# A change to a kernel

A Trainium2 kernel in Tile. Each change is traced through the code before it is run; then its result is given, and at the end why.

## The inputs

From the reference program:

~~~python
kernel_name = 'mk_perceiver_d2_seqx_r2_80a6e5'
~~~

The reference program's inputs, by name, type and shape:

~~~text
x: float32 [8, 64, 512]
ctx_1024: float32 [8, 1601, 512]
L0_xattn_Wq: float32 [512, 512]
L0_xattn_bq: float32 [512]
L0_xattn_Wk: float32 [512, 512]
L0_xattn_bk: float32 [512]
L0_xattn_Wv: float32 [512, 512]
L0_xattn_bv: float32 [512]
L0_xattn_Wo: float32 [512, 512]
L0_xattn_bo: float32 [512]
L0_attn_W_qkva: float32 [1536, 512]
L0_attn_gamma: float32 [512]
L0_ffn_router_w: float32 [512, 8]
L0_ffn_router_b: float32 [8]
L0_ffn_expert_w: float32 [8, 512, 512]
L0_ffn_expert_b: float32 [8, 512]
L1_xattn_Wk: float32 [512, 512]
L1_xattn_Wv: float32 [512, 512]
L1_xattn_bv: float32 [512]
L1_xattn_Wq: float32 [512, 512]
L1_xattn_bq: float32 [512]
L1_xattn_Wo: float32 [512, 512]
L1_xattn_bo: float32 [512]
L1_attn_Wq: float32 [512, 512]
L1_attn_bq: float32 [512]
L1_attn_Wl: float32 [512, 128]
L1_attn_bl: float32 [128]
L1_attn_Wk: float32 [128, 512]
L1_attn_bk: float32 [512]
L1_attn_Wv: float32 [128, 512]
L1_attn_bv: float32 [512]
L1_attn_Wo: float32 [512, 512]
L1_attn_bo: float32 [512]
L1_ffn_in_proj_w: float32 [1536, 512]
L1_ffn_in_proj_b: float32 [1536]
L1_ffn_out_proj_w: float32 [512, 512]
L1_ffn_out_proj_b: float32 [512]
L1_ffn_ln1_g: float32 [512]
L1_ffn_ln1_b: float32 [512]
L1_ffn_ln2_g: float32 [512]
L1_ffn_ln2_b: float32 [512]
L1_ffn_wg: float32 [512, 8]
L1_ffn_w1: float32 [8, 512, 2048]
L1_ffn_b1: float32 [8, 2048]
L1_ffn_w2: float32 [8, 2048, 512]
L1_ffn_b2: float32 [8, 512]
~~~

## The kernel

This version passes the check below. Parts that the changes do not touch are left out, as marked.

~~~python
from contextlib import ExitStack
import concourse.bass as bass
import concourse.tile as tile
from concourse import mybir
from concourse.bass import ts
from concourse.masks import make_identity
from concourse._compat import with_exitstack
F32 = mybir.dt.float32
AF = mybir.ActivationFunctionType
ALU = mybir.AluOpType
AX = mybir.AxisListType
PSUM = bass.MemoryType.PSUM
B, S, D = 8, 64, 512
NT = 4
# ... lines 15 to 20 stand in the diff
COLS = {}
_n = 0
for _name, _w in [
    ("L0_xattn_bq", 4), ("L0_xattn_bk", 4), ("L0_xattn_bv", 4), ("L0_attn_gamma", 4),
    ("L1_xattn_bq", 4), ("L1_xattn_bv", 4), ("L1_attn_bq", 4), ("L1_attn_bl", 1),
    ("L1_attn_bk", 4), ("L1_attn_bv", 4), ("L1_ffn_in_proj_b", 12), ("L1_ffn_b1", 128),
]:
    COLS[_name] = (_n, _n + _w)
    _n += _w
NCOLS = _n
ROWS = ["L0_xattn_bo", "L1_xattn_bo", "L1_attn_bo", "L1_attn_bv", "L1_ffn_out_proj_b",
        "L1_ffn_ln1_g", "L1_ffn_ln1_b", "L1_ffn_ln2_g", "L1_ffn_ln2_b"]
CMASK, CTRI, CONE, CIOTA, NCST = 0, 128, 256, 384, 896
@with_exitstack
def perceiver_kernel(ctx: ExitStack, tc: tile.TileContext, a: dict, out: bass.AP):
    nc = tc.nc
    const = ctx.enter_context(tc.tile_pool(name="const", bufs=1))
    small = ctx.enter_context(tc.tile_pool(name="small", bufs=4))
    pools = {}
    count = [0]
    def name(s):
        count[0] += 1
        return f"{s}_{count[0]}"
    def ps(tag, shape=(128, 512), bufs=None):
        n = name(tag)
        return pools["psum"].tile(list(shape), F32, tag=tag, name=n, bufs=bufs)
    def sm(shape, tag, bufs=None):
        return small.tile(list(shape), F32, tag=tag, name=name(tag), bufs=bufs)
    x = const.tile([128, NT, D], F32, tag="x", name="x")
    cols = const.tile([128, NCOLS], F32, tag="cols", name="cols")
    nc.sync.dma_start(cols, a["cols"])
    ident = const.tile([128, 128], F32, tag="ident", name="ident")
    make_identity(nc, ident)
    def col(nm, i=0):
        c = COLS[nm][0] + i
        return cols[:, c : c + 1]
    def load_w(pool, tag, src, bufs=None):
# ... lines 58 to 61 left out
    def load_row(pool, nm):
        r = pool.tile([128, D], F32, tag="row_" + nm, name=name("row_" + nm))
        nc.sync.dma_start(r, a["rows"][ROWS.index(nm)].partition_broadcast(128))
# ... lines 65 to 67 left out
    def rsqrt(dst, var):
        nc.gpsimd.tensor_scalar_add(dst, var, 1e-5)
        nc.gpsimd.tensor_tensor(dst, dst, half[:, 0:1], ALU.pow)
    def layer_norm(dst, src, g=None, b=None):
        st = sm([128, 6], "ln_st")
        nc.vector.bn_stats(st, src)
        mv = sm([128, 2], "ln_mv")
        nc.vector.bn_aggr(mv, st)
        rs = sm([128, 1], "ln_rs")
        rsqrt(rs, mv[:, 1:2])
        nc.vector.tensor_scalar(dst, src, mv[:, 0:1], rs, ALU.subtract, ALU.mult)
        if g is not None:
            nc.vector.tensor_mul(dst, dst, g)
            nc.vector.tensor_add(dst, dst, b)
    def transpose_rows(dst, src, scale=None, permute=False):
        for c in range(DC):
            p = ps("pt")
            for t in range(NT):
                nc.tensor.transpose(p[:, ts(t, 128)], src[:, t, ts(c, 128)], ident)
# ... lines 87 to 91 left out
            elif scale is not None:
                nc.vector.tensor_scalar_mul(dst[:, c, :], p, col(scale, c))
            elif c % 2:
                nc.scalar.copy(dst[:, c, :], p)
            else:
                nc.vector.tensor_copy(dst[:, c, :], p)
    def mm_T(p, w, off, xT):
        nk = xT.shape[1]
        for c in range(nk):
            nc.tensor.matmul(p, w[c][:, off : off + 128], xT[:, c, :], start=(c == 0), stop=(c == nk - 1))
    def linear_T(dst, w, xT, bias=None, boff=0, off0=0):
        for e in range(DC):
            p = ps("pp")
            mm_T(p, w, off0 + e * 128, xT)
            if bias is None:
# ... lines 107 to 109 left out
    def mm_rows(p, xT, t, w):
        nk = xT.shape[1]
        for c in range(nk):
            nc.tensor.matmul(p, xT[:, c, ts(t, 128)], w[c], start=(c == 0), stop=(c == nk - 1))
    def evac_max(s, c, n, p, mx, i):
        nc.vector.tensor_scalar(
            s[:, c : c + n], p[:, :n], 1.0, None, ALU.mult, ALU.max, accum_out=mx[:, i : i + 1]
        )
    def softmax_exp(s, mx, scale):
        m = sm([128, 1], "sx_m")
        nc.vector.reduce_max(m, mx, axis=AX.X)
        nm = sm([128, 1], "sx_nm")
        nc.vector.tensor_scalar_mul(nm, m, -scale)
        rs = sm([128, 1], "sx_rs")
        nc.scalar.activation(s, s, AF.Exp, bias=nm, scale=scale, accum_out=rs)
        rr = sm([128, 1], "sx_rr")
        nc.vector.reciprocal(rr, rs)
        return rr
    def transpose_probs(dst, s):
        for g in range(4):
            blocks = SB[4 * g : 4 * g + 4]
            p = ps("pt")
            for i, (s0, n) in enumerate(blocks):
                nc.tensor.transpose(p[:n, ts(i, 128)], s[:, s0 : s0 + n], ident)
# ... lines 134 to 136 left out
            if g % 2:
                nc.scalar.copy(o, p[:n, : k * 128])
            else:
                nc.vector.tensor_copy(o, p[:n, : k * 128])
    def small_softmax(v, groups, n, scale):
        m = sm([128, groups], "ss_m")
        nc.vector.reduce_max(m, v, axis=AX.X)
        nc.vector.tensor_sub(v, v, m.unsqueeze(2).to_broadcast([128, groups, n]))
        nc.scalar.activation(v, v, AF.Exp, scale=scale)
        r = sm([128, groups], "ss_r")
# ... lines 147 to 165 stand in the diff
    def transpose_small(dst, src):
        p = ps("pt")
        nc.tensor.transpose(p[:, :128], src.rearrange("p t e -> p (t e)"), ident)
        for t in range(NT):
            nc.vector.tensor_copy(dst[:, ts(t, 128)], p[32 * t : 32 * t + E, :128])
    def chunks(p):
        return p.rearrange("p (c t) -> p c t", c=DC)
    def scan_tile(t, w, tile_, bank):
        st = sm([128, 6], "ln_st")
        nc.vector.bn_stats(st, x[:, t, :])
        mv = sm([128, 2], "ln_mv")
        nc.vector.bn_aggr(mv, st)
        rs = sm([128, 1], "ln_rs")
        rsqrt(rs, mv[:, 1:2])
        nrm = sm([128, 1], "nrm", 2)
        nc.gpsimd.tensor_scalar(nrm, mv[:, 1:2], rs, rs, ALU.mult, ALU.mult)
        nc.gpsimd.tensor_scalar(nrm, nrm, float(D), 1e-24, ALU.mult, ALU.max)
        nc.gpsimd.tensor_tensor(nrm, nrm, half[:, 0:1], ALU.pow)
        nc.gpsimd.tensor_scalar(nrm, nrm, rs, float(D) ** 0.5, ALU.mult, ALU.mult)
        xn = tile_("xn")
        nc.vector.tensor_scalar(xn, x[:, t, :], mv[:, 0:1], nrm, ALU.subtract, ALU.mult)
        p = bank()
        for c in range(DC):
            nc.tensor.transpose(p[:, ts(c, 128)], xn[:, ts(c, 128)], ident)
        xnT = tile_("xnT")
        g0 = COLS["L0_attn_gamma"][0]
        nc.vector.tensor_mul(
            chunks(xnT), chunks(p), cols[:, g0 : g0 + DC].unsqueeze(2).to_broadcast([128, DC, 128])
        )
        def proj(i):
            p = bank()
            for e in range(DC):
                for c in range(DC):
                    nc.tensor.matmul(
                        p[:, ts(e, 128)], w[i][c][:, ts(e, 128)], xnT[:, ts(c, 128)], start=(c == 0), stop=(c == 3)
                    )
            return p
        g = tile_("g")
        nc.scalar.activation(g, proj(2), AF.Exp, scale=-1.0)
        nc.vector.tensor_scalar_add(g, g, 1.0)
        nc.vector.reciprocal(g, g)
        nc.gpsimd.memset(g.rearrange("p (s l) -> p s l", l=S)[:, :, 0:1], 0.0)
        y = tile_("y")
        nc.vector.tensor_tensor_scan(y, g, proj(1), 0.0, ALU.mult, ALU.add)
        nc.vector.tensor_mul(y, y, proj(0))
        p = bank()
# ... lines 212 to 217 stand in the diff
        kvp = st.enter_context(tc.tile_pool(name="kvp", bufs=4))
        scale = 32.0 ** -0.5
        pc = {}
        kT, kTt = {}, {}
        vU, vT = {}, {}
        tails = {}
        wk = xp.tile([128, DC, D], F32, tag="k", name="k")
        wv = xp.tile([128, DC, D], F32, tag="v", name="v")
        T = {nm: xp.tile([128, 4, 2, 256], F32, tag="T" + nm, name="T" + nm) for nm in "kv"}
        qT = xp.tile([128, DC, D], F32, tag="qT", name="qT")
# ... lines 228 to 230 left out
        def col2(nm, i):
            c = COLS[nm][0] + i
            return cols[:, c : c + 2]
        def piece():
            return kvp.tile([128, 2, 256], F32, tag="pc", name=name("pc"), bufs=11)
        def load_unit(b, u, between=None):
            A = {}
            for i, j in ((0, 0), (0, 1), (1, 0), (1, 1)):
                t = piece()
# ... lines 240 to 244 left out
                if between:
                    between.pop(0)()
            S = [piece() for _ in range(4)]
# ... lines 248 to 257 left out
        def load_kv(nm, w, j):
            nc.sync.dma_start(
                w[:, 2 * j : 2 * j + 2, :], a["L0_xattn_W" + nm][256 * j : 256 * j + 256].rearrange("(c p) e -> p c e", p=128)
            )
        def combine(nm, w):
            B_ = {(i, j): w[:, 2 * i : 2 * i + 2, ts(j, 256)] for i in range(2) for j in range(2)}
            t = T[nm]
# ... lines 265 to 268 left out
            W[nm] = (B_[0, 0], B_[1, 0], B_[1, 1], t[:, 3], t[:, 0], t[:, 1], t[:, 2])
        def winograd(mm, first, mid, put):
            s1 = first(mm(0))
            put(0, 0, mm(1), s1)
            u2 = mid(mm(5), s1, False)
            v5 = mid(mm(4), u2, True)
            put(0, 1, mm(2), v5)
            p7 = mm(6)
            put(1, 1, p7, v5)
            u3 = mid(p7, u2, False)
            put(1, 0, mm(3), u3)
        def temp():
            return kvp.tile([128, 512], F32, tag="tm", name=name("tm"), bufs=3)
        def project_k(b, u):
# ... lines 283 to 285 left out
            def mm(i):
                p = ps("pp", bufs=3)
                for e in range(2):
                    for d in range(2):
                        nc.tensor.matmul(
                            p[:, ts(e, 256)], Wk[i][:, d, ts(e, 128)], A[i][:, d, :], start=(d == 0), stop=(d == 1)
                        )
                return p
            def first(p):
# ... lines 295 to 300 left out
            def mid(p, s, more):
                t = temp()
                if more:
                    for e in range(2):
                        nc.vector.scalar_tensor_tensor(
                            t[:, ts(e, 256)], p[:, ts(e, 256)], dbk[:, e : e + 1], s[:, ts(e, 256)], ALU.add, ALU.add
# ... lines 307 to 316 left out
        def project_v(b, u):
# ... lines 318 to 321 left out
            def mm(i):
                p = ps("pp", bufs=3)
                for k in range(2):
                    for d in range(2):
                        nc.tensor.matmul(
                            p[:, ts(k, 256)], A[i][:, d, ts(k, 128)], Wv[i][:, d, :], start=(d == 0), stop=(d == 1)
                        )
                return p
            def first(p):
# ... lines 331 to 346 left out
                p = ps("pp", bufs=3)
# ... lines 348 to 358 left out
            p = ps("pp", bufs=3)
# ... lines 360 to 368 left out
        def scores(b, ec):
# ... lines 370 to 372 left out
                p = ps("psc", (128, 2, 512))
# ... lines 374 to 383 left out
            nm = sm([128, 2], "sx_nm")
            nc.vector.tensor_scalar_mul(nm, m, -scale)
            rs = sm([128, 2], "sx_rs")
# ... lines 387 to 393 left out
        def attend(b, ec, s, rs, pa, rq):
            for g in range(7):
# ... lines 396 to 398 left out
                p = ps("pt", (128, 2, 2, 128), 2)
# ... lines 400 to 408 left out
                for j in range(len(kts)):
                    k = 2 * g + j
                    for i in range(2):
                        nc.tensor.matmul(
                            pa[64 * i : 64 * i + 64, ec, :], values(b, k, 128 * ec + 64 * i),
                            pT[:n, j, i, :], start=(k == 0), stop=(k == 12),
                        )
            rr = sm([128, 2], "sx_rr")
            nc.vector.reciprocal(rr, rs)
# ... lines 418 to 423 left out
        def keep(b, pa, oU):
            for h in range(4):
                o = oU[32 * h : 32 * h + 32, :, ts(b % 2, 64)]
                v = pa[32 * h : 32 * h + 32, :, ts(h % 2, 64)]
                if h % 2:
                    nc.scalar.copy(o, v)
                else:
                    nc.vector.tensor_copy(o, v)
        def project_o(t, oU, rq):
            wo = []
            for e in range(DC):
                w = piece().rearrange("p a b -> p (a b)") if t < NT - 1 else last_wo[e]
                if t < NT - 1:
                    nc.sync.dma_start(w, a["L0_xattn_Wo"][ts(e, 128), :])
                wo.append(w)
            p = ps("pt", bufs=2)
            for e in range(DC):
                nc.tensor.transpose(p[:, ts(e, 128)], oU[:, e, :], ident)
            o = xq.tile([128, D], F32, tag="oX", name=name("o"), bufs=2)
            nc.vector.tensor_mul(
                o.rearrange("p (h d) -> p h d", h=16), p.rearrange("p (h d) -> p h d", h=16),
                rq.unsqueeze(2).to_broadcast([128, 16, 32]),
            )
            p = ps("pt", bufs=2)
            for e in range(DC):
                nc.tensor.transpose(p[:, ts(e, 128)], o[:, ts(e, 128)], ident)
            oT = xq.tile([128, DC, 128], F32, tag="oX", name=name("oT"), bufs=2)
            for e in range(DC):
                nc.vector.tensor_scalar_add(oT[:, e, :], p[:, ts(e, 128)], col("L0_xattn_bv", e))
            p = ps("pt", bufs=2)
# ... lines 454 to 456 left out
        with tc.tile_pool(name="qp", bufs=1) as qp:
            load_kv("k", wk, 0)
            load_unit(0, 0, [lambda: load_kv("k", wk, 1)] + 3 * [lambda: None])
# ... lines 460 to 462 left out
            wq = load_w(qp, "wq", a["L0_xattn_Wq"])
            load_unit(0, 1)
            bo = load_row(qp, "L0_xattn_bo")
# ... lines 466 to 468 left out
            xn = qp.tile([128, NT, D], F32, tag="xn", name="xn")
            xnT = qp.tile([128, DC, D], F32, tag="xnT", name="xnT")
            combine("k", wk)
# ... lines 472 to 475 left out
            for t in range(NT):
                layer_norm(xn[:, t, :], x[:, t, :])
                nc.gpsimd.tensor_add(x[:, t, :], x[:, t, :], bo)
            for c in range(DC):
                p = ps("pt", bufs=2)
                for t in range(NT):
                    nc.tensor.transpose(p[:, ts(t, 128)], xn[:, t, ts(c, 128)], ident)
                if c % 2:
                    nc.scalar.copy(xnT[:, c, :], p)
                else:
                    nc.vector.tensor_copy(xnT[:, c, :], p)
            for e in range(DC):
                p = ps("pt", bufs=2)
                mm_T(p, [wq[:, c, :] for c in range(DC)], e * 128, xnT)
                nc.scalar.activation(qT[:, e, :], p, AF.Identity, bias=col("L0_xattn_bq", e))
        xq = st.enter_context(tc.tile_pool(name="xq", bufs=1))
        queries(0)
        project_k(0, 1)
        tail_k(0)
        project_v(0, 1)
        load_unit(0, 2)
        project_k(0, 2)
        nxt = scores(0, 0)
        tail_v(0)
        project_v(0, 2)
# ... lines 501 to 506 stand in the diff
                        if i in (1, 2):
                            w = [piece().rearrange("p a b -> p (a b)") for _ in range(2)]
                        else:
                            w = kvp.tile([128, 2, D], F32, tag="vU", name=name("wl"), bufs=10)
                            w = [w[:, 0, :], w[:, 1, :]]
                        for k in range(2):
# ... lines 513 to 518 stand in the diff
            more = b + 1 < B
            if more:
                queries(b + 1)
                load_unit(b + 1, 0)
            pa = ps("pa", (128, DC, 128))
            for ec in range(DC):
                cur = nxt
                if ec < 3:
# ... lines 527 to 539 left out
                        if b % 2:
                            load_tail((b + 1) // 2)
                            tail_k((b + 1) // 2)
                        tail_v(b + 1)
                        nxt = scores(b + 1, 0)
                attend(b, ec, *cur, pa, rq)
                if more and ec == 3:
                    project_v(b + 1, 2)
# ... lines 548 to 555 stand in the diff
    rings = [wp]
    def ring_tile():
        r = rings.pop(0)
        rings.append(r)
        return r.tile([128, 2, D], F32, tag="w", name=name("w"))
    def weights(src):
        w = []
        for j in range(2):
            t = ring_tile()
            nc.sync.dma_start(t, src[256 * j : 256 * j + 256, :].rearrange("(c p) e -> p c e", p=128))
            w += [t[:, 0, :], t[:, 1, :]]
# ... lines 567 to 630 stand in the diff
        nc.tensor.matmul(p, w, m, start=start, stop=stop)
        n = m.free_size()
        clock[0] += share * max(2 * 0.85 * n, 230.0)
    def flip(p, v):
        nc.tensor.transpose(p, v, ident)
        clock[0] += 137.0
    class Event:
        at = None
        def set(self, later=0.0):
            self.at = clock[0] + later
    def interleave(threads):
        live = [[0.0, depth, th] for depth, th in threads]
        def ready(r):
            if isinstance(r[0], Event):
                return 1e12 if r[0].at is None else r[0].at
# ... lines 646 to 656 left out
    def row(nm, pool=None, bufs=3):
        r = (pool or md).tile([128, D], F32, tag="row", name=name("row"), bufs=bufs)
        nc.sync.dma_start(r, a["rows"][ROWS.index(nm)].partition_broadcast(128))
        return r
    def t1(nm):
        return ml.tile([128, D], F32, tag="t1", name=name(nm), bufs=6)
    def t2(nm):
        return md.tile([128, D], F32, tag="t2", name=name(nm), bufs=14)
    def resident(nm, src):
        w = ml.tile([128, src.shape[0] // 128, src.shape[1]], F32, tag=nm, name=nm, bufs=1)
        nc.sync.dma_start(w, src.rearrange("(c p) e -> p c e", p=128))
        return w
    def proj_tile(p, w, xT):
        nk = len(w)
        for e in range(DC):
            for c in range(nk):
                mm(p[:, ts(e, 128)], w[c][:, ts(e, 128)], xT[:, ts(c, 128)], c == 0, c == nk - 1)
    def rows_tile(p, w, xT):
        for c in range(DC):
            mm(p, xT[:, ts(c, 128)], w[c], c == 0, c == 3)
    def add_cols(dst, p, nm, k=0):
        c0 = COLS[nm][0] + k
        nc.vector.tensor_add(
            chunks(dst), chunks(p), cols[:, c0 : c0 + DC].unsqueeze(2).to_broadcast([128, DC, 128])
        )
    def split(w):
        return [w[:, c, :] for c in range(w.shape[1])]
    def flip_tile(v):
        p = ps("pt")
        for c in range(DC):
            flip(p[:, ts(c, 128)], v[:, ts(c, 128)])
        return p
    COPY, NORM, SOFT, SMALL = 1000.0, 4300.0, 3500.0, 5400.0
    x_in = [Event() for _ in range(NT)]
    q_in = [Event() for _ in range(2)]
    s_in = [Event() for _ in range(NT)]
    x_mid = [Event() for _ in range(NT)]
# ... lines 694 to 717 stand in the diff
            xT1.append(big("xT1"))
            qT1.append(big("qT1"))
            qkT.append(big("qkT"))
        for t in (2 * h, 2 * h + 1):
            yield x_in[t]
            nc.scalar.copy(xT1[0][:, :, ts(t, 128)], chunks(flip_tile(xns[t])))
        yield COPY
        r = ts(h, 256)
        for src, w, dst in ((xT1[0], wq, qT1[0]), (qT1[0], wk, qkT[0])):
            for e2 in range(2):
                p = ps("pp")
                for e in (2 * e2, 2 * e2 + 1):
                    o = p[:, ts(e % 2, 256)]
                    for c in range(DC):
                        mm(o, w[c][:, ts(e, 128)], src[:, c, r], c == 0, c == 3)
                for e in (2 * e2, 2 * e2 + 1):
                    o = p[:, ts(e % 2, 256)]
                    if dst is qT1[0]:
# ... lines 736 to 738 left out
                yield 0.0
            yield COPY
        q_in[h].set()
    scale = 512.0 ** -0.5
    def scores1(bp):
        yield q_in[bp // 2]
        s = ml.tile([128, SK], F32, tag="s", name=name("s"))
        mx = sm([128, 4], "mx")
        for c, (c0, n) in enumerate(CH):
            if clock[0] < held[0]:
                yield held[0] - clock[0]
            p = ps("psc")
            if c < 3:
                kts = []
                for h in range(2):
                    k = []
                    for j in range(2):
# ... lines 756 to 759 left out
                        k += split(kt)
                    kts.append(k)
            else:
                kt = ml.tile([128, 2, DC, n], F32, tag="ct", name=name("ct"))
# ... lines 764 to 768 left out
            for d in range(DC):
                for h in range(2):
                    mm(
# ... lines 772 to 775 left out
            if c < 2:
                yield 0.0
        if bp == NT - 1:
            scored.set()
        probs1[bp] = s, softmax_exp(s, mx, scale)
        s_in[bp].set(SOFT)
# ... lines 782 to 785 left out
    def latent_weights():
        for n in ("Wv", "Wo"):
            w = big("w" + n)
            nc.sync.dma_start(w, a["L1_xattn_" + n].rearrange("(c p) e -> p c e", p=128))
            wvo.append(w)
        lw["q"] = resident("lwq", a["L1_attn_Wq"])
        lw["l"] = resident("wl", a["L1_attn_Wl"])
        lw["kv"] = ml.tile([128, 2, D], F32, tag="wkv", name="wkv", bufs=1)
# ... lines 794 to 796 left out
        lw["bo"], lw["bv"] = row("L1_attn_bo", ml), row("L1_attn_bv", ml)
    lw = {}
    def attend1(bp):
        yield s_in[bp]
# ... lines 801 to 803 left out
        acc = ps("pa")
# ... lines 805 to 821 left out
        def turn(c):
            blocks = SB[4 * c : 4 * c + 4]
            r = blocks[0][1]
            p = ps("pt")
            for i, (s0, _) in enumerate(blocks):
                flip(p[:r, ts(i, 128)], s[:, s0 : s0 + r])
            pT = t1("pT")
            w = len(blocks) * 128
            if c % 2:
                nc.scalar.copy(pT[:r, :w], p[:r, :w])
            else:
                nc.vector.tensor_copy(pT[:r, :w], p[:r, :w])
            return pT
# ... lines 835 to 855 left out
        p = ps("pp")
# ... lines 857 to 860 left out
        p = ps("pp")
# ... lines 862 to 867 left out
        nc.gpsimd.tensor_add(x[:, bp, :], x[:, bp, :], lw["bo"])
        x_mid[bp].set(COPY + NORM)
    def latent(t):
        yield x_mid[t]
        xn = xns[t]
        xnT = t2("xnT")
        nc.scalar.copy(xnT, flip_tile(xn))
        yield COPY
        p = ps("pp")
# ... lines 877 to 880 left out
        p = ps("pp")
# ... lines 882 to 884 left out
        p = ps("pp")
# ... lines 886 to 888 left out
        p = ps("pp")
# ... lines 890 to 893 left out
        banks = [ps("psc") for _ in range(2)]
# ... lines 895 to 903 left out
        for i in range(2):
# ... lines 905 to 911 left out
            rs = md.tile([128, 8], F32, tag="la_r", name=name("la_r"))
# ... lines 913 to 926 left out
        banks = [ps("pp") for _ in range(2)]
# ... lines 928 to 946 left out
        p = ps("pp")
# ... lines 948 to 951 left out
        if t == NT - 1:
            latents.close()
            rings.append(ctx.enter_context(tc.tile_pool(name="wp2", bufs=14, reuse_waits="tile")))
    mh = {}
    SPAN = [(0, 64), (64, 96), (96, 128)]
    def mha_turn():
        for t in range(NT):
# ... lines 959 to 971 left out
            if t:
                yield COPY
                x_t[t - 1].set()
    x_t = [Event() for _ in range(3)]
# ... lines 976 to 979 left out
    def mha():
        yield x_t[0]
        yield scored
        w = [weights(a["L1_ffn_in_proj_w"][:, ts(i, D)]) for i in range(3)]
        wo = weights(a["L1_ffn_out_proj_w"])
        dst = [big("qT")]
        for k, (c0, c1) in enumerate(SPAN):
            if k:
                yield x_t[k]
            for i in range(2):
                if k == 0 and i == 1:
                    yield crossed
                    dst.append(big("kT"))
                m = c1 - c0
                es = 1 if m < 64 else 2
                for e0 in range(0, DC, 4 // es):
                    p = ps("pp")
                    for e in range(e0, e0 + 4 // es):
                        o = p[:, ts(e - e0, 4 * m)].rearrange("p (g m) -> p g m", g=4)
                        for c in range(DC):
                            mm(o, w[i][c][:, ts(e, 128)], part(mh["x"][:, c, :], c0, c1), c == 0, c == 3)
                    b0 = COLS["L1_ffn_in_proj_b"][0] + 4 * i + e0
                    n = 4 // es
                    nc.vector.tensor_add(
                        dst[i][:, e0 : e0 + n, :].rearrange("p e (g m) -> p e g m", g=4)[:, :, :, c0:c1],
                        p.rearrange("p (e g m) -> p e g m", e=n, g=4),
                        cols[:, b0 : b0 + n].unsqueeze(2).unsqueeze(3).to_broadcast([128, n, 4, m]),
                    )
                    yield 0.0
        vr = []
        def value(g):
            p = ps("pp")
            for c in range(DC):
                mm(p, mh["x"][:, c, ts(g, 128)], w[2][c], c == 0, c == 3)
            v = t2("vr")
            nc.scalar.copy(v, p)
            vr.append(v)
        oT = big("oT")
        pbs = []
        def score(g):
            p = ps("psc")
            for h in range(4):
                mm(p[:, ts(h, 128)], dst[0][:, h, ts(g, 128)], dst[1][:, h, ts(g, 128)])
            pb = t2("pb")
            v = pb.rearrange("p (h k) -> p h k", h=4)
            nc.vector.tensor_add(v, p.rearrange("p (h k) -> p h k", h=4), mh["mask"].unsqueeze(1).to_broadcast([128, 4, 128]))
            m = md.tile([128, 8], F32, tag="la_m", name=name("la_m"))
            nc.vector.reduce_max(m[:, :4], v, axis=AX.X)
            nc.vector.tensor_sub(v, v, m[:, :4].unsqueeze(2).to_broadcast([128, 4, 128]))
            nc.scalar.activation(pb, pb, AF.Exp, scale=128.0 ** -0.5)
            rs = md.tile([128, 8], F32, tag="la_r", name=name("la_r"))
            nc.vector.reduce_sum(rs[:, :4], v, axis=AX.X)
            nc.vector.reciprocal(rs[:, :4], rs[:, :4])
            nc.gpsimd.tensor_mul(v, v, rs[:, :4].unsqueeze(2).to_broadcast([128, 4, 128]))
            pbs.append(pb)
        def turn(g):
            pT = t2("pT")
            nc.scalar.copy(pT, flip_tile(pbs[g]))
            return pT
        def weigh(g, pT):
            p = ps("pa")
            for h in range(4):
                mm(p[:, ts(h, 128)], vr[g][:, ts(h, 128)], pT[:, ts(h, 128)])
# ... lines 1043 to 1052 left out
        pT0 = turn(0)
        score(3)
        value(2)
        pT1 = turn(1)
        weigh(0, pT0)
        value(3)
        pT2 = turn(2)
        weigh(1, pT1)
        pT3 = turn(3)
# ... lines 1062 to 1068 stand in the diff
    mh["mask"] = md.tile([128, 128], F32, tag="mask", name="mask", bufs=1)
    nc.vector.tensor_copy(
        mh["mask"].rearrange("p (b c) -> p b c", c=16), m16.unsqueeze(1).to_broadcast([128, 8, 16])
    )
    mh["ob"], mh["g1"], mh["b1"] = [row("L1_ffn_" + n) for n in ("out_proj_b", "ln1_g", "ln1_b")]
    held_order = ctx.enter_context(tc.manual_schedule(engines={mybir.EngineType.PE}))
    interleave(
        [(t, latent(t)) for t in range(NT)]
        + [(t - 1.1, attend1(t)) for t in range(NT)]
# ... lines 1078 to 1084 stand in the diff
    def affine_norm(dst, src, g, b):
        st = sm([128, 6], "ln_st")
        nc.vector.bn_stats(st, src)
        mv = sm([128, 2], "ln_mv")
        nc.vector.bn_aggr(mv, st)
        rs = sm([128, 1], "ln_rs")
# ... lines 1091 to 1097 stand in the diff
    def out_rows(t):
        p = ps("pp")
        for c in range(DC):
            mm(p, mh["o"][:, c, ts(t, 128)], mh["wo"][c], c == 0, c == 3)
        nc.vector.tensor_add(y1[:, t, :], y1[:, t, :], p)
        affine_norm(y1[:, t, :], y1[:, t, :], mh["g1"], mh["b1"])
    def turn_rows(t):
        nc.scalar.copy(yT[:, :, ts(t, 128)], chunks(flip_tile(y1[:, t, :])))
    def logits(t):
        for c in range(DC):
            mm(plg[:, t, :], yT[:, c, ts(t, 128)], rw[:, c, :], c == 0, c == 3)
    for step in (
        (out_rows, 0), (out_rows, 1), (out_rows, 2), (turn_rows, 0), (out_rows, 3), (logits, 0), (turn_rows, 1),
        (logits, 1), (turn_rows, 2), (logits, 2), (turn_rows, 3), (logits, 3),
    ):
        step[0](step[1])
    tri, ones = cst[:, CTRI : CTRI + 128], cst[:, CONE : CONE + 128]
    lg = sm([128, NT, E], "lg", 1)
    nc.vector.tensor_copy(lg, plg)
    oh, gate, idx = route(lg, iota)
    p = ps("pa", (128, NT, E))
    for t in range(NT):
        mm(p[:, t:, :], tri if t == 0 else ones, oh[:, : NT - t, :] if t else oh, t == 0, t == NT - 1)
    plc = sm([128, NT, E], "plc", 1)
    nc.vector.tensor_mul(plc, oh, p)
    loc = sm([128, NT], "loc", 1)
    nc.vector.reduce_sum(loc, plc, axis=AX.X)
    over = sm([128, NT], "over", 1)
    nc.vector.tensor_scalar(over, loc, float(CAP), 1e4, ALU.is_ge, ALU.mult)
    slot = sm([128, NT], "slot", 1)
    nc.vector.tensor_scalar(slot, idx, float(E), float(CAP), ALU.add, ALU.mult)
    nc.vector.tensor_add(slot, slot, loc)
    nc.vector.tensor_add(slot, slot, over)
    xdT, dT = big("xdT"), big("dT")
    g2, b2 = [row("L1_ffn_" + n) for n in ("ln2_g", "ln2_b")]
    halves = [slice(0, 64), slice(64, 128)]
    disps, eb, hTs, yes = {}, {}, {}, {}
    def dispatch2(q):
        d = t2("disp")
        disps[q] = d
        for t in range(NT):
            nc.vector.tensor_scalar(d[:, ts(t, 128)], iota[:, ts(q, 128)], slot[:, t : t + 1], None, ALU.is_equal)
        p = ps("pp")
        for c in range(DC):
            for t in range(NT):
                mm(p[:, ts(c, 128)], y1[:, t, ts(c, 128)], d[:, ts(t, 128)], t == 0, t == 3)
        nc.vector.tensor_copy(xdT[:, :, ts(q, 128)], chunks(p))
        e = t2("eb")
        for h in range(2):
            nc.sync.dma_start(e[halves[h], :], a["L1_ffn_b2"][2 * q + h].partition_broadcast(64))
        eb[q] = e
    def places2(q):
        nc.scalar.copy(dT[:, q, :], flip_tile(disps[q]))
    def first2(q, j):
        ws = [weights(a["L1_ffn_w1"][2 * q + h, :, ts(j, D)]) for h in range(2)]
        if j == 0:
            hTs[q] = big("hT").rearrange("p c (f s) -> p (c f) s", s=128)
        p = ps("psc")
        for c in range(DC):
            for h in range(2):
                mm(p[halves[h], :], xdT[:, c, ts(2 * q + h, CAP)], ws[h][c], c == 0, c == 3, 0.5)
        hr = t2("hr")
        nc.scalar.copy(hr, p)
        hTs[q, j] = hr
    def turn2(q, j):
        k = COLS["L1_ffn_b1"][0] + 32 * q
        bias = cols[:, k : k + 32].rearrange("p (e f) -> p f e", e=2)
        p = flip_tile(hTs[q, j])
        nc.vector.tensor_add(
            hTs[q][:, 4 * j : 4 * j + 4, :].rearrange("p f (e s) -> p f e s", e=2),
            p.rearrange("p (f e s) -> p f e s", f=4, e=2),
            bias[:, 4 * j : 4 * j + 4, :].unsqueeze(3).to_broadcast([128, 4, 2, CAP]),
        )
    pys = {}
    def second2(q, j):
        if j == 0:
            pys[q] = ps("pa")
        ws = [weights(a["L1_ffn_w2"][2 * q + h, ts(j, D), :]) for h in range(2)]
        for f in range(4):
            for h in range(2):
                mm(pys[q][halves[h], :], hTs[q][:, 4 * j + f, halves[h]], ws[h][f], j + f == 0, j == 3 and f == 3, 0.5)
        if j == 3:
            ye = t2("ye")
            nc.vector.tensor_add(ye, pys[q], eb[q])
            yes[q] = ye
    def combine2(q, t):
        p = ps(("pp", "pt")[t % 2])
        mm(p, dT[:, q, ts(t, 128)], yes[q])
# ... lines 1186 to 1261 left out
~~~

## The check

Each version is built for the chip and then run in the instruction-level simulator with its race detector on. The run must end, and the outputs must be finite and agree with the reference within bounds. A version can fail by a data race, a semaphore race, a deadlock, NaN or inf, wrong values, a read of memory that it has not written, or a refusal by the build. The simulator fills memory that was never written with NaN and refuses most reads of bytes that still belong to an earlier tile. Tile gives a tile its slot at its first write; tiles of one tag take their slots in the order in which the code first writes them, while other ready work may be reordered; a deadlock over slots is found when the kernel is built.

## Change 1, to the kernel above

~~~diff
--- before.py
+++ after.py
@@ -15,6 +15,8 @@
 DC = 4
 SK = 1601
 E, FF, CAP = 8, 2048, 64
+WE = 6
+SLOTS = 11
 CH = [(0, 512), (512, 512), (1024, 512), (1536, 65)]
 KC = [(0, 384), (384, 384), (768, 384), (1152, 449)]
 SB = [(i * 128, min(128, SK - i * 128)) for i in range(13)]
@@ -147,19 +149,21 @@
         nc.vector.reduce_sum(r, v, axis=AX.X)
         nc.vector.reciprocal(r, r)
         nc.vector.tensor_mul(v, v, r.unsqueeze(2).to_broadcast([128, groups, n]))
-    def route(logits, iota, n=NT):
+    def route(logits, iota, n=NT, oh=None, gate=None):
         m = sm([128, n], "rt_m%d" % n, 1 if n == NT else 2)
         nc.vector.reduce_max(m, logits, axis=AX.X)
         d = sm([128, n, E], "rt_d%d" % n, 1 if n == NT else 2)
         nc.vector.tensor_sub(d, logits, m.unsqueeze(2).to_broadcast([128, n, E]))
-        oh = sm([128, n, E], "rt_oh%d" % n, 1 if n == NT else 2)
+        if oh is None:
+            oh = sm([128, n, E], "rt_oh%d" % n, 1)
         nc.vector.tensor_scalar(oh, d, 0.0, -float(E), ALU.is_equal, ALU.mult)
         nc.vector.tensor_add(oh, oh, iota[:, :E].unsqueeze(1).to_broadcast([128, n, E]))
         idx = sm([128, n], "rt_idx%d" % n, 1 if n == NT else 2)
         nc.vector.tensor_reduce(idx, oh, axis=AX.X, op=ALU.min)
         nc.vector.tensor_tensor(oh, oh, idx.unsqueeze(2).to_broadcast([128, n, E]), ALU.is_equal)
         nc.scalar.activation(d, d, AF.Exp)
-        gate = sm([128, n], "rt_g%d" % n, 1 if n == NT else 2)
+        if gate is None:
+            gate = sm([128, n], "rt_g%d" % n, 1)
         nc.vector.reduce_sum(gate, d, axis=AX.X)
         nc.vector.reciprocal(gate, gate)
         return oh, gate, idx
@@ -212,6 +216,12 @@
         for c in range(DC):
             nc.tensor.transpose(p[:, ts(c, 128)], y[:, ts(c, 128)], ident)
         nc.vector.tensor_add(x[:, t, :], x[:, t, :], p)
+    ohs, wgt = [sm([128, NT, E], nm, 1) for nm in ("ohs", "wgt0")]
+    gates = sm([128, NT], "gates", 1)
+    posi = small.tile([128, NT], mybir.dt.int32, tag="posi", name="posi", bufs=1)
+    wrow = small.tile([128, SLOTS], mybir.dt.int32, tag="wrow", name="wrow", bufs=1)
+    xsd, ysd = [tc.dram_tile((SLOTS * 128, D), F32, name=nm) for nm in ("xsd", "ysd")]
+    scatters = []
     with ExitStack() as st:
         pools["psum"] = st.enter_context(tc.tile_pool(name="psum0", bufs=1, space=PSUM))
         xp = st.enter_context(tc.tile_pool(name="xp", bufs=1))
@@ -501,6 +511,13 @@
         oU = rq = None
         last_wo, w_scan = [], [[], [], []]
         for b in range(B):
+            if b == 1:
+                zero = sm([128, 64], "zero", 1)
+                nc.gpsimd.memset(zero, 0.0)
+                for s in range(SLOTS):
+                    nc.sync.dma_start(
+                        xsd[ts(s, 128), :].rearrange("p (r c) -> p r c", c=64), zero.unsqueeze(1).to_broadcast([128, 8, 64])
+                    )
             if b == B - 1:
                 for i in (2, 1, 0, 3):
                     for c in range(0, DC, 2):
@@ -513,6 +530,18 @@
                             src = a["L0_xattn_Wo"] if i == 3 else a["L0_attn_W_qkva"][:, ts(i, D)]
                             nc.sync.dma_start(w[k], src[ts(c + k, 128), :])
                         (last_wo if i == 3 else w_scan[i]).extend(w)
+                c3 = piece().rearrange("p a b -> p (a b)")
+                nc.sync.dma_start(c3[:, :384], a["cst"][:, CTRI : CTRI + 384])
+                tri0, ones0, iota0 = [c3[:, ts(i, 128)] for i in range(3)]
+                nc.vector.tensor_mul(c3[:, 384:], iota0, ident)
+                line = sm([128, 1], "sl_line", 1)
+                nc.vector.reduce_sum(line, c3[:, 384:], axis=AX.X)
+                steps = sm([128, NT], "sl_steps", 1)
+                nc.vector.tensor_scalar_mul(steps, iota0[:, :NT], 128.0)
+                rw0 = sm([128, DC, E], "rw0", 1)
+                nc.sync.dma_start(rw0, a["L0_ffn_router_w"].rearrange("(p c) e -> p c e", c=DC))
+                rb0 = sm([128, E], "rb0", 1)
+                nc.sync.dma_start(rb0, a["L0_ffn_router_b"].partition_broadcast(128))
             if b % 2 == 0:
                 oU = xq.tile([128, DC, 128], F32, tag="oX", name=name("oU"), bufs=2)
                 rq = sm([128, 16], "rq")
@@ -548,8 +577,81 @@
             keep(b, pa, oU)
             if b % 2:
                 project_o(b // 2, oU, rq)
+        def spare():
+            s = xq.tile([128, SK], F32, tag="s", name=name("sp"), bufs=4)
+            return [s[:, ts(i, 512)] for i in range(3)]
+        def route_tile(t, xr, xT, bank):
+            st_ = sm([128, 6], "ln_st")
+            nc.vector.bn_stats(st_, x[:, t, :])
+            mv = sm([128, 2], "ln_mv")
+            nc.vector.bn_aggr(mv, st_)
+            rs = sm([128, 1], "ln_rs")
+            rsqrt(rs, mv[:, 1:2])
+            nc.vector.tensor_scalar(
+                xr.rearrange("p (c q) -> p c q", c=DC), x[:, t, :].rearrange("p (q c) -> p c q", c=DC),
+                mv[:, 0:1], rs, ALU.subtract, ALU.mult,
+            )
+            p = bank()
+            for c in range(DC):
+                nc.tensor.transpose(p[:, ts(c, 128)], xr[:, ts(c, 128)], ident)
+            nc.scalar.copy(xT, p)
+            p = bank()
+            for c in range(DC):
+                nc.tensor.matmul(p[:, :E], xT[:, ts(c, 128)], rw0[:, c, :], start=(c == 0), stop=(c == 3))
+            lg = sm([128, 1, E], "lg0", 2)
+            nc.vector.tensor_add(lg[:, 0, :], p[:, :E], rb0)
+            route(lg, iota0, 1, ohs[:, t : t + 1, :], gates[:, t : t + 1])
+            nc.vector.tensor_scalar_mul(wgt[:, t, :], ohs[:, t, :], gates[:, t : t + 1])
+        first = spare() + spare()
+        turn = lambda: ps("pt", bufs=2)
+        scan_tile(NT - 1, w_scan, lambda nm: first.pop(0), turn)
+        xr = {NT - 1: first.pop(0)}
+        route_tile(NT - 1, xr[NT - 1], first.pop(0), turn)
+        kept, turned = spare(), spare()
         for t in range(NT - 1):
             scan_tile(t, w_scan, lambda nm: temp(), lambda: ps("pp", bufs=3))
+            xr[t] = kept[t]
+            route_tile(t, xr[t], turned[t], lambda: ps("pa"))
+        pl = ps("psc", (128, 2, 512))
+        rank, total = pl[:, 0, : NT * E].rearrange("p (t e) -> p t e", e=E), pl[:, 1, :E]
+        for t in range(NT):
+            nc.tensor.matmul(
+                rank[:, t:, :], tri0 if t == 0 else ones0, ohs[:, : NT - t, :] if t else ohs, start=(t == 0), stop=(t == NT - 1)
+            )
+        for t in range(NT):
+            nc.tensor.matmul(total, ones0, ohs[:, t, :], start=(t == 0), stop=(t == NT - 1))
+        work = xq.tile([128, D], F32, tag="oX", name="work", bufs=2)
+        full = work[:, : E * NT].rearrange("p (e k) -> p e k", e=E)
+        nc.vector.tensor_tensor(
+            full, total.unsqueeze(2).to_broadcast([128, E, NT]), steps.unsqueeze(1).to_broadcast([128, E, NT]), ALU.is_gt
+        )
+        used, upto = work[:, 32:40], work[:, 40:48]
+        nc.vector.reduce_sum(used, full, axis=AX.X)
+        nc.vector.tensor_tensor_scan(upto, ones0[:, :E], used, 0.0, ALU.mult, ALU.add)
+        nc.vector.tensor_sub(used, upto, used)
+        place = work[:, 64:96].rearrange("p (t e) -> p t e", e=E)
+        nc.vector.scalar_tensor_tensor(
+            place, used.unsqueeze(1).to_broadcast([128, NT, E]), 128.0, rank, ALU.mult, ALU.add
+        )
+        nc.vector.tensor_mul(place, place, ohs)
+        pos = work[:, 96 : 96 + NT]
+        nc.vector.reduce_sum(pos, place, axis=AX.X)
+        nc.vector.tensor_copy(posi, pos)
+        for t in range(NT):
+            scatters.append(
+                nc.gpsimd.indirect_dma_start(
+                    xsd, bass.IndirectOffsetOnAxis(ap=posi[:, t : t + 1], axis=0), xr[t], None
+                )
+            )
+        past = work[:, 128 : 128 + SLOTS * E].rearrange("p (s e) -> p s e", e=E)
+        nc.vector.tensor_tensor(
+            past, upto.unsqueeze(1).to_broadcast([128, SLOTS, E]), iota0[:, :SLOTS].unsqueeze(2).to_broadcast([128, SLOTS, E]),
+            ALU.is_le,
+        )
+        whose = work[:, 256 : 256 + SLOTS]
+        nc.vector.reduce_sum(whose, past, axis=AX.X)
+        nc.vector.tensor_scalar(whose, whose, float(E - 1), 128.0, ALU.min, ALU.mult)
+        nc.vector.tensor_scalar(wrow, whose, line, None, ALU.add)
     pools["psum"] = ctx.enter_context(tc.tile_pool(name="psum", bufs=2, space=PSUM, reuse_waits="tile"))
     act = ctx.enter_context(tc.tile_pool(name="act", bufs=4, reuse_waits="tile"))
     wp = ctx.enter_context(tc.tile_pool(name="wp", bufs=14, reuse_waits="tile"))
@@ -567,64 +669,18 @@
         return w
     def big(nm):
         return act.tile([128, 4, D], F32, tag="act", name=name(nm))
-    rw = act.tile([128, DC, E], F32, tag="rw", name="rw", bufs=2)
-    nc.sync.dma_start(rw, a["L0_ffn_router_w"].rearrange("(c p) e -> p c e", p=128))
+    rw = act.tile([128, DC, E], F32, tag="rw", name="rw", bufs=1)
     cst = act.tile([128, NCST], F32, tag="cst", name="cst", bufs=1)
     iota = cst[:, CIOTA : CIOTA + 512]
-    rb = act.tile([128, E], F32, tag="rb", name="rb", bufs=1)
-    nc.sync.dma_start(rb, a["L0_ffn_router_b"].partition_broadcast(128))
+    nc.sync.dma_start(cst, a["cst"])
     eb = act.tile([E, D], F32, tag="sq", name="eb", bufs=2)
     nc.sync.dma_start(eb, a["L0_ffn_expert_b"])
-    def router_logits(xT, w):
-        p = ps("pa", (128, NT, E))
-        for t in range(NT):
-            mm_rows(p[:, t, :], xT, t, [w[:, c, :] for c in range(DC)])
-        return p
-    xn = big("xn")
-    xnT = big("xnT")
-    wgt = sm([128, NT, E], "wgt0", 1)
     wgtT = act.tile([E, D], F32, tag="sq", name="wgtT", bufs=2)
-    def dispatch(t):
-        layer_norm(xn[:, t, :], x[:, t, :])
-        p = ps("pt")
-        for c in range(DC):
-            nc.tensor.transpose(p[:, ts(c, 128)], xn[:, t, ts(c, 128)], ident)
-        nc.scalar.copy(xnT[:, t, :], p)
-        p = ps("pa")
-        for c in range(DC):
-            nc.tensor.matmul(p[:, :E], xnT[:, t, ts(c, 128)], rw[:, c, :], start=(c == 0), stop=(c == 3))
-        lg = sm([128, 1, E], "lg0", 2)
-        nc.vector.tensor_add(lg[:, 0, :], p[:, :E], rb)
-        oh, gate, _ = route(lg, iota, 1)
-        nc.vector.tensor_scalar_mul(wgt[:, t, :], oh[:, 0, :], gate)
-        p = ps("pa")
-        nc.tensor.transpose(p[:E, :128], wgt[:, t, :], ident)
-        nc.vector.tensor_copy(wgtT[:, ts(t, 128)], p[:E, :128])
-        p = ps("psc")
-        nc.tensor.matmul(p, wgtT[:, ts(t, 128)], eb, start=True, stop=True)
-        nc.vector.tensor_add(x[:, t, :], x[:, t, :], p)
-    def expert(e, t, w, mm=nc.tensor.matmul):
-        p = ps("pp")
-        for c in range(DC):
-            mm(p, xnT[:, t, ts(c, 128)], w[c], start=(c == 0), stop=(c == 3))
-        nc.vector.scalar_tensor_tensor(x[:, t, :], p, wgt[:, t, e : e + 1], x[:, t, :], ALU.mult, ALU.add)
-    w0 = weights(a["L0_ffn_expert_w"][0])
-    nc.sync.dma_start(cst, a["cst"])
-    for t in range(NT - 1):
-        dispatch(t)
-    ws = [weights(a["L0_attn_W_qkva"][:, ts(i, D)]) for i in (2, 1, 0)][::-1]
-    ys = big("ys")
-    parts = [ys[:, i, :] for i in range(4)]
-    scan_tile(
-        NT - 1, ws, lambda nm: parts.pop(0), lambda: ps("psc")
-    )
-    for t in range(NT - 1):
-        expert(0, t, w0)
-    dispatch(NT - 1)
-    expert(0, NT - 1, w0)
     md = ctx.enter_context(tc.tile_pool(name="md", bufs=2, reuse_waits="tile"))
+    routed = ctx.enter_context(ExitStack())
+    we = routed.enter_context(tc.tile_pool(name="we", bufs=1, reuse_waits="tile"))
     latents = ctx.enter_context(ExitStack())
-    ml = latents.enter_context(tc.tile_pool(name="ml", bufs=2, reuse_waits="tile"))
+    ml = None
     xf = act.tile([128, NT, D], F32, tag="y1", name="xf", bufs=1)
     clock = [0.0]
     def mm(p, w, m, start=True, stop=True, share=1.0):
@@ -694,24 +750,69 @@
     x_out = [Event() for _ in range(NT)]
     xns, probs1 = {}, {}
     wq, wk = [], []
-    def last_experts():
-        for e in range(1, E - 2):
-            w = weights(a["L0_ffn_expert_w"][e])
-            for t in range(NT):
-                expert(e, t, w, mm)
-                yield 0.0
-        w = [weights(a["L0_ffn_expert_w"][e]) for e in (E - 2, E - 1)]
+    def slots():
+        bo = we.tile([128, D], F32, tag="bo", name="bo")
+        nc.sync.dma_start(bo, a["rows"][ROWS.index("L1_xattn_bo")].partition_broadcast(128))
+        for n in ("q", "k"):
+            (wq if n == "q" else wk).extend(weights(a["L1_xattn_W" + n]) if n == "k" else split(whole("L1_xattn_Wq")))
+        table = a["L0_ffn_expert_w"].rearrange("e (p c) d -> (e p) (c d)", c=DC)
+        ws, xs, xsT = {}, {}, {}
+        def fetch(s):
+            ws[s] = we.tile([128, DC * D], F32, tag="we", name=name("we"), bufs=WE)
+            nc.gpsimd.indirect_dma_start(
+                ws[s], None, table, bass.IndirectOffsetOnAxis(ap=wrow[:, s : s + 1], axis=0)
+            )
+        def rows(s):
+            xs[s] = t2("xs")
+            nc.scalar.dma_start(xs[s], xsd[ts(s, 128), :])
+        def turn(s):
+            xsT[s] = t2("xsT")
+            nc.scalar.copy(xsT[s], flip_tile(xs[s]))
+        for s in range(WE):
+            fetch(s)
+        for s in range(4):
+            rows(s)
+        for s in range(2):
+            turn(s)
+            yield 0.0
+        for s in range(SLOTS):
+            p = ps("pp")
+            for c in range(DC):
+                mm(p, xsT[s][:, ts(c, 128)], ws[s][:, ts(c, D)], c == 0, c == 3)
+            y = t2("ys")
+            nc.vector.tensor_copy(y, p)
+            nc.scalar.dma_start(ysd[ts(s, 128), :], y)
+            if s + WE < SLOTS:
+                fetch(s + WE)
+            if s + 4 < SLOTS:
+                rows(s + 4)
+            if s + 2 < SLOTS:
+                turn(s + 2)
+            if s < NT:
+                expert_bias(s)
+            yield 0.0
         for t in range(NT):
-            for i in range(2):
-                expert(E - 2 + i, t, w[i], mm)
+            g = t2("g")
+            nc.gpsimd.indirect_dma_start(g, None, ysd, bass.IndirectOffsetOnAxis(ap=posi[:, t : t + 1], axis=0))
+            nc.vector.scalar_tensor_tensor(x[:, t, :], g, gates[:, t : t + 1], x[:, t, :], ALU.mult, ALU.add)
             xns[t] = t2("xn")
             layer_norm(xns[t], x[:, t, :])
             nc.gpsimd.tensor_add(x[:, t, :], x[:, t, :], bo)
-            x_in[t].set(NORM)
-            if t == 0:
-                wq.extend(weights(a["L1_xattn_Wq"]))
-                wk.extend(weights(a["L1_xattn_Wk"]))
-            yield 0.0
+            x_in[t].set(6000.0 + NORM + t * COPY)
+        routed.close()
+        nonlocal ml
+        ml = latents.enter_context(tc.tile_pool(name="ml", bufs=2, reuse_waits="tile"))
+    def expert_bias(t):
+        p = ps("pa")
+        flip(p[:E, :128], wgt[:, t, :])
+        nc.vector.tensor_copy(wgtT[:, ts(t, 128)], p[:E, :128])
+        p = ps("psc")
+        mm(p, wgtT[:, ts(t, 128)], eb)
+        nc.vector.tensor_add(x[:, t, :], x[:, t, :], p)
+    def whole(nm):
+        w = big(nm)
+        nc.sync.dma_start(w, a[nm].rearrange("(c p) e -> p c e", p=128))
+        return w
     xT1, qT1, qkT = [], [], []
     def queries1(h):
         if h == 0:
@@ -1062,7 +1163,6 @@
         weigh(2, pT2)
         weigh(3, pT3)
         mh["o"], mh["wo"] = oT, wo
-    bo = row("L1_xattn_bo", ml)
     m16 = md.tile([128, 16], F32, tag="m16", name="m16", bufs=1)
     nc.vector.reduce_sum(m16, ident.rearrange("p (b c) -> p c b", c=16), axis=AX.X)
     nc.vector.tensor_scalar(m16, m16, -1.0, 1e30, ALU.add, ALU.mult)
@@ -1078,7 +1178,7 @@
         + [(t - 2.2, scores1(t)) for t in range(NT)]
         + [(-9, mha_turn())]
         + [(20 + h, queries1(h)) for h in range(2)]
-        + [(30, last_experts()), (40, mha())]
+        + [(30, slots()), (40, mha())]
     )
     rings[:] = [wp] * 6 + [rings[-1]] * 14 + [wp] * 8
     y1 = xf
@@ -1091,7 +1191,6 @@
         rsqrt(rs, mv[:, 1:2])
         nc.vector.scalar_tensor_tensor(src, src, mv[:, 0:1], g, ALU.subtract, ALU.mult)
         nc.vector.scalar_tensor_tensor(dst, src, rs, b, ALU.mult, ALU.add)
-    rw = act.tile([128, DC, E], F32, tag="rw", name="wg", bufs=2)
     nc.sync.dma_start(rw, a["L1_ffn_wg"].rearrange("(c p) e -> p c e", p=128))
     yT = big("yT")
     plg = ps("pa", (128, NT, E))
~~~

### Trace

1. Hunks in order.
- Constants `WE = 6`, `SLOTS = 11`.
- `route` accepts outside `oh` and `gate`.
- New `ohs`, `wgt0`, `gates`, int32 `posi`, `wrow`; DRAM `xsd`, `ysd` of (1408, 512).
- At `b == 1`: eleven DMAs of zeros into `xsd`.
- At `b == B - 1`: `c3` from tag `pc`, `line`, `steps`, `rw0`, `rb0`.
- `spare` (tag `s` in `xq`, bufs 4), `route_tile`, scan of tile 3 moved here, `rank`/`total` in `psc`, `work` (tag `oX`), scatter into `xsd`, `wrow`.
- Dense layer-0 routing removed; `rw` to bufs 1; pool `we`; `ml` opened later.
- `last_experts` replaced by `slots`, `expert_bias`, `whole`.
- Old `bo` and second `rw` tile removed.

2. Tag `pc`, 11 slots, at b = 7. The weight loop takes 2 × 2 × 2 = 8 pieces for `w_scan[2]` and `w_scan[1]`, and `c3` is the ninth. All nine live until the scans end. Can earlier pieces block them? `more` is false at b = 7, so no `load_unit` follows, and `project_o(3)` uses `last_wo`. The last `load_unit`/`project_v(7, 2)` belong to b = 6 and depend on nothing from b = 7. Nine of eleven fits.

3. Contents of `c3`. `CTRI : CTRI + 384` is columns 128 to 511: tri, ones, and the first 128 iota columns. `c3[:, 384:]` is written by `tensor_mul` before `reduce_sum` reads it, so `line[p] = iota[p, p]`. What does iota hold? `route` builds `oh = iota - 8` at the maximum, so `idx = e - 8` if iota is 0, 1, 2…; the passing `slot = (idx + E) * CAP + loc` needs exactly that. Hence `line[p] = p` and `steps` = 0, 128, 256, 384.

4. Tag `s` in `xq`, `bufs=4`. `SK` = 1601 covers 3 × 512 = 1536. `first` has six parts: `scan_tile` pops `xn`, `xnT`, `g`, `y`; then `xr[3]` and its `xT`. So spare 1 holds xn, xnT, g, and spare 2 holds y, xr[3], xT. `kept` and `turned` make four. Spare 2 and `kept` live until the scatters; at most four slots are held, and the score tiles are finished by the last `attend`. The score tile's allocation and its `bufs` are in lines left out. Each part is written whole before its read: `tensor_scalar` into `xr`, `scalar.copy` into `xT`.

5. PSUM in `psum0`: `pp` 3 banks, `psc` (128, 2, 512) 2, `pt` 2, `pa` 1, total 8. `ps("pa")` at (128, 512) is 2 KiB, the same as (128, 4, 128), so nothing grows. In `route_tile` with one `pa` slot, the transposes' tile is read by `scalar.copy(xT, p)`, then released; the second tile's matmuls need `xT` anyway, so no cycle. In `scan_tile(3)` with two `pt` slots: transposes (slot A, freed by the `xnT` multiply), `proj(2)` freed by Exp, `proj(1)` by the scan, `proj(0)` by the multiply, then the last bank. Each is consumed before the next-but-one is written.

6. Column permutation. `xr[:, c*128 + q] = xn[:, 4q + c]`. After the transpose, chunk c, partition q holds feature 4q + c. `rw0` is loaded as `"(p c) e -> p c e"`, so `rw0[q, c]` is row 4q + c. The expert table `"e (p c) d -> (e p) (c d)"` gives row e·128 + p, columns c·512 onward, as `W[e][4p + c]`, and `ws[s][:, ts(c, D)]` meets `xsT[s][:, ts(c, 128)]`. All three agree; the outputs `y` are in natural column order.

7. `rank` and `total`. `rank` is 32 columns in bank 0, `total` 8 columns in bank 1. Does the second `start` clear the first group's bits? The Trainium skill, "PSUM — Partial Sum Buffer", says the clearing covers only the bank holding the output, so bank 0 is untouched. Trip 0 writes `tri0ᵀ·ohs` to all four t. Trip 1 adds the counts of tiles 0..2 to t = 1..3; trip 3 adds tile 0 to t = 3. So `rank[t]` is the in-tile prefix plus all earlier tiles. Is the prefix exclusive? The passing layer-1 code tests `loc >= CAP` and adds `loc` to `e * CAP` over slots 0..63, which fits only a count starting at 0; the values of `cst` are not printed.

8. Slot arithmetic. `used[e]` = number of steps below `total[e]` = ceil(total/128). The scan with `ones0` gives the inclusive sum `upto`, and `used` becomes the start slot. Worst case: seven experts with one token and one with 505 gives 7 + 4 = 11; twelve slots would need more than 512 tokens, since the sum is at most (512 + 8·127)/128 = 11.9. Highest `pos` is below 11 × 128 = 1408, and positions are unique. For totals of 64 each, `upto` = 1..8; `past[s, e] = upto[e] <= s` gives `whose` = 0..7 for s = 0..7, and 8 clamped to 7 for s = 8..10. `wrow` is at most 7·128 + 127 = 1023, inside 1024 rows. Ranges in `work`: 0:32, 32:48, 64:96, 96:100, 128:216, 256:267, disjoint and written first. `full` and `place` each take one PSUM input. Integers are exact on conversion to int32.

9. DRAM ordering. `xsd` is written by SP (zeros), then by GpSimd scatters, then read by ScalarE DMAs in `rows`. The Trainium skill, "DMA: Bandwidth & Descriptors", says only a completion wait orders DMAs. `xsd` and `ysd` are `tc.dram_tile` tiles, and the scatter names the whole `xsd` as its output, so Tile's access history puts it after the zeros and before the reads. The list `scatters` is filled and not used in the printed lines; no manual edge is shown. All 1408 rows are zeroed (8 × 64 = 512 columns, broadcast on the source), so unused slots compute finite zeros, and all eleven `ysd` blocks are written before the gathers.

10. Tag `t2`, 14 slots: four `xs`, two or three `xsT`, one `y` at once. Tag `we`, 6 slots: `fetch(s + 6)` comes after slot s's matmuls. Tag `act`, 4 slots: `xn`, `xnT`, `ys` are gone, `whole` adds Wq; with `xT1`, `qT1`, `qkT` that is four. Wq is freed after `queries1(1)`, so a fifth tile can likely wait safely.

11. `ml = None`. `x_in[t].set`, `routed.close()` and the opening of `ml` occur with no `yield` between them, and printed users of `ml` wait on events downstream of `x_in`. `we` closes before `ml` opens, last-in first-out. `rw` is first written by the `L1_ffn_wg` load, before `logits`. `expert_bias(s)` runs for s = 0..3, before the residual add with `gates` and the norm; `bo` is added after the norm as before. The SBUF total cannot be formed; `we` needs 50 KiB and does not coexist with `ml`.

12. Weighing. No certain fault appears. The riskiest access is `dma_start(xs[s], xsd[...])` after the scatter, closed by `tc.dram_tile` making `xsd` tracked. Possible but unshown: lack of space for `we` or `xq`, or a `bufs` mismatch on tag `s`. A pass is expected.

Verdict before the run: it passes the check (chance of passing: 62 in 100).

### Result

The version passed the check.

## Why change 1 passed

A near version produced NaN or inf:

~~~text
NonfiniteError: xsd_78 has 37888 nan elements, 57.8125%
~~~

From that version to this one:

~~~diff
--- before.py
+++ after.py
@@ -512,4 +512,11 @@
         last_wo, w_scan = [], [[], [], []]
         for b in range(B):
+            if b == 1:
+                zero = sm([128, 64], "zero", 1)
+                nc.gpsimd.memset(zero, 0.0)
+                for s in range(SLOTS):
+                    nc.sync.dma_start(
+                        xsd[ts(s, 128), :].rearrange("p (r c) -> p r c", c=64), zero.unsqueeze(1).to_broadcast([128, 8, 64])
+                    )
             if b == B - 1:
                 for i in (2, 1, 0, 3):
~~~

The scatter writes only 512 of the 1408 rows of `xsd`, one per token, while `rows(s)` reads whole 128-row blocks with `nc.scalar.dma_start(xs[s], xsd[ts(s, 128), :])` for all `SLOTS`. The other 896 rows are kept defined by the `if b == 1:` block: `nc.gpsimd.memset(zero, 0.0)`, then eleven DMAs that cover 8 × 64 = 512 columns of every row.

The near version lacks that block. The rule is the check's own: memory never written holds NaN, and a NaN on the way fails the run. The message gives 37888 NaN elements at 57.8125%, so the region is 65536 elements, one 128 × 512 block; 37888 / 512 = 74 rows empty, 54 filled. The reader is likely `rows(0)`; the message names only `xsd_78`.

The zeros must land before the scatter. The Trainium skill, "DMA: Bandwidth & Descriptors", says only a completion wait orders such DMAs; `xsd` comes from `tc.dram_tile`, and the race detector raised nothing.

On a chip, stale rows, if finite, would likely stay in their own rows of `y`, which the gather by `posi` never selects (not run). The earlier passing kernel had no `xsd`.

The trace in hindsight. The forecast was right. Step 9 decided it: all 1408 rows are zeroed before the block reads. Step 12 ranked the ordering after the scatter as the chief risk; the near run shows the zero fill was what stood between pass and NaN.

Resting on left-out lines or inference: step 3 (values of iota), step 4 (`bufs` of the score tile), step 7 (exclusive `tri0`), step 9 (Tile tracking DRAM tiles), steps 10 and 11 (other users of `act` and `ml`). The pass settles, for the build and simulator, the space for `we` and `xq`, tag `s`, the prefix, and the DRAM ordering.

To carry over. When an indexed scatter fills only some rows of a DRAM buffer that is later read in whole blocks, count rows written against rows read and find the fill that covers the rest, ordered before the scatter.
